# A change to a kernel

A Trainium2 kernel in Tile for eight cores. Each change is traced through the code before it is run; then its result is given, and at the end why.

## The inputs

From the reference program:

~~~python
kernel_name = 'mk_prb_d1_jaxref_r4_a6d52a'
~~~

The reference program's inputs, by name, type and shape, before any split over the cores:

~~~text
L0_attn_x: bfloat16 [1, 4096, 256]
L0_attn_Wq: bfloat16 [256, 256]
L0_attn_bq: bfloat16 [256]
L0_attn_Wk: bfloat16 [256, 256]
L0_attn_bk: bfloat16 [256]
L0_attn_Wv: bfloat16 [256, 256]
L0_attn_bv: bfloat16 [256]
L0_attn_Wo: bfloat16 [256, 256]
L0_attn_bo: bfloat16 [256]
L0_attn_gamma: bfloat16 [256]
L0_attn_beta: bfloat16 [256]
L0_attn_W1: bfloat16 [256, 1024]
L0_attn_b1: bfloat16 [1024]
L0_attn_W2: bfloat16 [1024, 256]
L0_attn_b2: bfloat16 [256]
L0_ffn_gate_w: bfloat16 [8, 256]
L0_ffn_gate_b: bfloat16 [8]
L0_ffn_up_w: bfloat16 [8, 816, 256]
L0_ffn_up_b: bfloat16 [8, 816]
L0_ffn_gp_w: bfloat16 [8, 816, 256]
L0_ffn_gp_b: bfloat16 [8, 816]
L0_ffn_down_w: bfloat16 [8, 256, 816]
L0_ffn_down_b: bfloat16 [8, 256]
~~~

## The kernel

This version passes the check below. Lines that stand in the diff are not repeated here, as marked.

~~~python
# ... lines 1 to 11 stand in the diff
    nc = tc.nc
    x = ins["L0_attn_x"][0]
# ... lines 14 to 65 stand in the diff
            u = cp.tile([128, 2, F], BF, name=f"uT{e}")
            d = cp.tile([128, 7, D], BF, name=f"dT{e}")
            nc.sync.dma_start_transpose(out=g[:], in_=ins["L0_ffn_gp_w"][e])
            nc.sync.dma_start_transpose(out=u[:], in_=ins["L0_ffn_up_w"][e])
            nc.sync.dma_start_transpose(out=d[:, 0:6, :], in_=ins["L0_ffn_down_w"][e][:, 0:768])
# ... lines 71 to 121 stand in the diff
            for i in range(n):
# ... lines 123 to 143 stand in the diff
            for t in range(4):
                nc.tensor.transpose(p[:, t * 128:(t + 1) * 128], xn[:, t, k * 128:(k + 1) * 128], ident[:])
# ... lines 146 to 196 stand in the diff
                for h in range(8):
                    nc.tensor.transpose(p[:, h * 128:(h + 1) * 128], P[:, h, kt * 128:(kt + 1) * 128], ident[:])
                nc.vector.tensor_copy(PT[:, kt, :, :], p[:].rearrange("p (h q) -> p h q", h=8))
            O = ps()
            for h in range(8):
                for kt in range(2):
                    nc.tensor.matmul(O[:, h * 33:(h + 1) * 33], PT[:, kt, h, :], v[:, t + kt, h, :],
                                     start=kt == 0, stop=kt == 1)
            Ov = O[:, 0:264].rearrange("p (h d) -> p h d", h=8)
            rc = wp.tile([128, 8, 1], FP, name="rc")
            nc.vector.reciprocal(rc[:], Ov[:, :, 32:33])
            o = wp.tile([128, 8, 32], BF, name="o")
            nc.vector.tensor_tensor(out=o[:], in0=Ov[:, :, 0:32], in1=rc[:].broadcast_to([128, 8, 32]), op=ALU.mult)
            oT = wp.tile([128, 2, 128], BF, name="oT")
            p = psb()
            of = o[:].rearrange("p h d -> p (h d)")
            for k in range(2):
                nc.tensor.transpose(p[:, k * 128:(k + 1) * 128], of[:, k * 128:(k + 1) * 128], ident[:])
# ... lines 215 to 312 stand in the diff
            (recv,) = cc.sems
            cc.remote_dma_broadcast_einops(ev, fin[:].rearrange("p t d -> p (t d)"), remote_sem=recv, repeat="R p f -> S p R f")
            cc.wait_inc(recv, 16, acquire=[every[:]])
        nc.sync.dma_start(out=out[:, :].rearrange("(r t p) d -> p r t d", r=8, p=128), in_=every[:])
~~~

## The check

Each version is built for the chip and then run in the instruction-level simulator with its race detector on. The run must end, and the outputs must be finite and agree with the reference within bounds. A version can fail by a data race, a semaphore race, a deadlock, NaN or inf, wrong values, a read of memory that it has not written, or a refusal by the build. The simulator fills memory that was never written with NaN and refuses most reads of bytes that still belong to an earlier tile. Tile gives a tile its slot at its first write; tiles of one tag take their slots in the order in which the code first writes them, while other ready work may be reordered; a deadlock over slots is found when the kernel is built.

## Change 1, to the kernel above

~~~diff
--- before.py
+++ after.py
@@ -1,11 +1,17 @@
 import concourse.bass as bass
 from concourse import mybir
+from concourse.dve_ops import TENSOR_MUL_SAT
 FP = mybir.dt.float32
 BF = mybir.dt.bfloat16
+I32 = mybir.dt.int32
+I16 = mybir.dt.int16
+U32 = mybir.dt.uint32
 ACT = mybir.ActivationFunctionType
 ALU = mybir.AluOpType
 AX = mybir.AxisListType
+ENG = mybir.EngineType
 NEG = -1e30
+BIG = 3.0e38
 def input_shard_spec():
     return {}
 def kernel(tc, ins, outs):
@@ -14,52 +20,55 @@
     out = outs[0][0]
     D, T, E, F, FF = 256, 512, 8, 816, 1024
     scale = 32.0 ** -0.5
+    why = "the core index is in range(8)"
     with tc.sbuf_pool(name="const", bufs=1) as cp, \
          tc.sbuf_pool(name="work", bufs=2) as wp, \
-         tc.psum_pool(name="psS", bufs=1) as psS, \
+         tc.psum_pool(name="psS", bufs=2) as psS, \
          tc.psum_pool(name="psM", bufs=4) as psM:
+        def ps():
+            return psM.tile([128, 512], FP, name="mm", tag="mm")
+        def psb():
+            return psM.tile([128, 1024], BF, name="mmb", tag="mm")
         pid_s = nc.sync.partition_id()
         own = cp.tile([128, 4, D], BF, name="x_own")
         halo = cp.tile([128, D], BF, name="x_halo")
+        lstart = nc.s_assert_within(pid_s * T - (pid_s > 0) * 64, 0, 4032, skip_runtime_bounds_check_because=why)
+        rstart = nc.s_assert_within(pid_s * T + T - (pid_s > 6) * 64, 0, 4032, skip_runtime_bounds_check_because=why)
         nc.sync.dma_start(out=own[:], in_=x[bass.ds(pid_s * T, T), :].rearrange("(t p) d -> p t d", p=128))
-        lstart = nc.s_assert_within(pid_s * T - (pid_s > 0) * 64, 0, 4032, skip_runtime_bounds_check_because="the core index is in range(8)")
-        rstart = nc.s_assert_within(pid_s * T + T - (pid_s > 6) * 64, 0, 4032, skip_runtime_bounds_check_because="the core index is in range(8)")
         nc.sync.dma_start(out=halo[0:64, :], in_=x[bass.ds(lstart, 64), :])
         nc.sync.dma_start(out=halo[64:128, :], in_=x[bass.ds(rstart, 64), :])
-        wq = cp.tile([128, 2, D], BF, name="wq")
-        wk = cp.tile([128, 2, D], BF, name="wk")
-        wv = cp.tile([128, 2, D], BF, name="wv")
-        wo = cp.tile([128, 2, D], BF, name="wo")
-        for t, n in ((wq, "Wq"), (wk, "Wk"), (wv, "Wv"), (wo, "Wo")):
-            nc.scalar.dma_start(out=t[:], in_=ins["L0_attn_" + n][:, :].rearrange("(k p) n -> p k n", p=128))
+        W = {}
+        for n in ("Wk", "Wq", "Wv", "Wo"):
+            W[n] = cp.tile([128, 2, D], BF, name=n)
+            nc.sync.dma_start(out=W[n][:], in_=ins["L0_attn_" + n][:, :].rearrange("(k p) n -> p k n", p=128))
+        wq, wk, wv, wo = W["Wq"], W["Wk"], W["Wv"], W["Wo"]
         w1 = cp.tile([128, 2, FF], BF, name="w1")
         w2 = cp.tile([128, 8, D], BF, name="w2")
-        nc.scalar.dma_start(out=w1[:], in_=ins["L0_attn_W1"][:, :].rearrange("(k p) n -> p k n", p=128))
-        nc.scalar.dma_start(out=w2[:], in_=ins["L0_attn_W2"][:, :].rearrange("(k p) n -> p k n", p=128))
-        rows = cp.tile([1, 3, D], BF, name="rows")
-        for i, n in enumerate(("bv", "bo", "b2")):
-            nc.scalar.dma_start(out=rows[:, i, :], in_=ins["L0_attn_" + n][None, :])
-        gbrow = cp.tile([1, E], BF, name="gbrow")
-        nc.scalar.dma_start(out=gbrow[:], in_=ins["L0_ffn_gate_b"][None, :])
-        gw = cp.tile([E, D], BF, name="gw")
-        nc.scalar.dma_start(out=gw[:], in_=ins["L0_ffn_gate_w"][:, :])
-        db = cp.tile([E, D], BF, name="db")
-        nc.scalar.dma_start(out=db[:], in_=ins["L0_ffn_down_b"][:, :])
-        brow = cp.tile([16, 128], BF, name="brow")
-        nc.scalar.dma_start(out=brow[0:2, :], in_=ins["L0_attn_bq"][:].rearrange("(a b) -> a b", b=128))
-        nc.scalar.dma_start(out=brow[2:4, :], in_=ins["L0_attn_bk"][:].rearrange("(a b) -> a b", b=128))
-        nc.scalar.dma_start(out=brow[4:6, :], in_=ins["L0_attn_gamma"][:].rearrange("(a b) -> a b", b=128))
-        nc.scalar.dma_start(out=brow[6:8, :], in_=ins["L0_attn_beta"][:].rearrange("(a b) -> a b", b=128))
-        nc.scalar.dma_start(out=brow[8:16, :], in_=ins["L0_attn_b1"][:].rearrange("(a b) -> a b", b=128))
-        mrow = cp.tile([112, 128], BF, name="mrow")
+        RQ, RK, RV, RG, RB, R1, RD, RGW, RGP = 0, 2, 4, 6, 8, 10, 18, 34, 50
+        brow = cp.tile([128, 128], BF, name="brow")
+        nc.gpsimd.memset(brow[:], 0.0)
+        def row(eng, at, n, src):
+            eng.dma_start(out=brow[at:at + n, :], in_=src)
+        two = "(a b) -> a b"
+        row(nc.scalar, RQ, 2, ins["L0_attn_bq"][:].rearrange(two, b=128))
+        row(nc.scalar, RK, 2, ins["L0_attn_bk"][:].rearrange(two, b=128))
+        row(nc.scalar, RGW, 16, ins["L0_ffn_gate_w"][:, :].rearrange("e (k b) -> (e k) b", b=128))
+        row(nc.scalar, RV, 2, ins["L0_attn_bv"][:].rearrange(two, b=128))
+        row(nc.gpsimd, RG, 2, ins["L0_attn_gamma"][:].rearrange(two, b=128))
+        row(nc.gpsimd, RB, 2, ins["L0_attn_beta"][:].rearrange(two, b=128))
+        row(nc.gpsimd, R1, 8, ins["L0_attn_b1"][:].rearrange(two, b=128))
+        row(nc.gpsimd, RD, 16, ins["L0_ffn_down_b"][:, :].rearrange("e (k b) -> (e k) b", b=128))
         gpb, upb = ins["L0_ffn_gp_b"], ins["L0_ffn_up_b"]
-        nc.scalar.dma_start(out=mrow[0:48, :], in_=gpb[:, 0:768].rearrange("e (m b) -> e m b", b=128))
-        nc.scalar.dma_start(out=mrow[48:56, :], in_=gpb[:, 688:816])
-        nc.scalar.dma_start(out=mrow[56:104, :], in_=upb[:, 0:768].rearrange("e (m b) -> e m b", b=128))
-        nc.scalar.dma_start(out=mrow[104:112, :], in_=upb[:, 688:816])
-        gb_bc = cp.tile([128, 2, D], BF, name="gb_bc")
-        nc.scalar.dma_start(out=gb_bc[:, 0, :], in_=ins["L0_attn_gamma"][None, :].broadcast_to([128, D]))
-        nc.scalar.dma_start(out=gb_bc[:, 1, :], in_=ins["L0_attn_beta"][None, :].broadcast_to([128, D]))
+        row(nc.gpsimd, RGP, 48, gpb[:, 0:768].rearrange("e (m b) -> e m b", b=128))
+        row(nc.gpsimd, RGP + 48, 8, gpb[:, 688:816])
+        ubr = cp.tile([128, F], BF, name="ubr")
+        nc.gpsimd.memset(ubr[:], 0.0)
+        nc.gpsimd.dma_start(out=ubr[0:E, :], in_=upb[:, :])
+        bc = cp.tile([128, 4, D], BF, name="bc")
+        for i, n in enumerate(("gamma", "beta", "b2", "bo")):
+            nc.gpsimd.dma_start(out=bc[:, i, :], in_=ins["L0_attn_" + n][None, :].broadcast_to([128, D]))
+        gbb = cp.tile([128, 1, E], BF, name="gbb")
+        nc.scalar.dma_start(out=gbb[:, 0, :], in_=ins["L0_ffn_gate_b"][None, :].broadcast_to([128, E]))
         gT, uT, dT = [], [], []
         for e in range(E):
             g = cp.tile([128, 2, F], BF, name=f"gT{e}")
@@ -71,51 +80,50 @@
             nc.sync.dma_start_transpose(out=d[:, 6:7, :], in_=ins["L0_ffn_down_w"][e][:, 688:816])
             nc.gpsimd.memset(d[0:80, 6, :], 0.0)
             gT.append(g); uT.append(u); dT.append(d)
+            if e == 0:
+                nc.sync.dma_start(out=w1[:], in_=ins["L0_attn_W1"][:, :].rearrange("(k p) n -> p k n", p=128))
+                nc.sync.dma_start(out=w2[:], in_=ins["L0_attn_W2"][:, :].rearrange("(k p) n -> p k n", p=128))
         ident = cp.tile([128, 128], BF, name="ident")
         nc.gpsimd.memset(ident[:], 0.0)
         nc.gpsimd.affine_select(out=ident[:], in_=ident[:], compare_op=ALU.not_equal, fill=1.0,
                                 base=0, pattern=[[-1, 128]], channel_multiplier=1)
-        ones = cp.tile([1, 128], BF, name="ones")
+        ones = cp.tile([128, 128], BF, name="ones")
         nc.gpsimd.memset(ones[:], 1.0)
-        eps = cp.tile([128, 1], FP, name="eps")
-        nc.gpsimd.memset(eps[:], 1e-5)
+        zero = cp.tile([128, 128], BF, name="zero")
+        nc.gpsimd.memset(zero[:], 0.0)
+        mhalf = cp.tile([128, 8], FP, name="mhalf")
+        nc.gpsimd.memset(mhalf[:], -0.5)
+        tri = cp.tile([128, 128], BF, name="tri")
+        nc.gpsimd.memset(tri[:], 1.0)
+        nc.gpsimd.affine_select(out=tri[:], in_=tri[:], compare_op=ALU.is_ge, fill=0.0,
+                                base=0, pattern=[[1, 128]], channel_multiplier=-1)
         masks = cp.tile([128, 3, 256], BF, name="masks")
-        nc.gpsimd.memset(masks[:, 1, :], 0.0)
-        nc.gpsimd.affine_select(out=masks[:, 1, :], in_=masks[:, 1, :], compare_op=ALU.is_ge, fill=NEG,
-                                base=0, pattern=[[1, 256]], channel_multiplier=-1)
-        nc.gpsimd.affine_select(out=masks[:, 1, :], in_=masks[:, 1, :], compare_op=ALU.is_ge, fill=NEG,
-                                base=128, pattern=[[-1, 256]], channel_multiplier=1)
+        nc.gpsimd.memset(masks[:], 0.0)
+        for i in range(3):
+            nc.gpsimd.affine_select(out=masks[:, i, :], in_=masks[:, i, :], compare_op=ALU.is_ge, fill=NEG,
+                                    base=0, pattern=[[1, 256]], channel_multiplier=-1)
+            nc.gpsimd.affine_select(out=masks[:, i, :], in_=masks[:, i, :], compare_op=ALU.is_ge, fill=NEG,
+                                    base=128, pattern=[[-1, 256]], channel_multiplier=1)
         tab = cp.tile([128, 9, 64], BF, name="tab")
         nc.gpsimd.memset(tab[:], 0.0)
         nc.gpsimd.memset(tab[:, 0, :], NEG)
         nc.gpsimd.memset(tab[:, 8, :], NEG)
-        pid_v = nc.vector.partition_id()
-        nc.vector.tensor_copy(masks[:, 0, :], masks[:, 1, :])
-        nc.vector.tensor_copy(masks[:, 2, :], masks[:, 1, :])
-        nc.vector.tensor_tensor(out=masks[:, 0, 0:64], in0=masks[:, 1, 0:64],
+        pid_v = nc.gpsimd.partition_id()
+        nc.gpsimd.tensor_tensor(out=masks[:, 0, 0:64], in0=masks[:, 0, 0:64],
                                 in1=tab[:, bass.ds(pid_v, 1), :], op=ALU.add)
-        nc.vector.tensor_tensor(out=masks[:, 2, 192:256], in0=masks[:, 1, 192:256],
+        nc.gpsimd.tensor_tensor(out=masks[:, 2, 192:256], in0=masks[:, 2, 192:256],
                                 in1=tab[:, bass.ds(pid_v + 1, 1), :], op=ALU.add)
-        def ps():
-            return psM.tile([128, 512], FP, name="mm", tag="mm")
-        def psb():
-            return psM.tile([128, 1024], BF, name="mmb", tag="mm")
-        bcol = cp.tile([128, 16], FP, name="bcol")
-        p = psb()
-        nc.tensor.transpose(p[:, 0:16], brow[:], ident[0:16, 0:16])
-        nc.vector.tensor_copy(bcol[:], p[:, 0:16])
-        mcol = cp.tile([128, 112], FP, name="mcol")
-        p = psb()
-        nc.tensor.transpose(p[:, 0:112], mrow[:], ident[0:112, 0:112])
-        nc.vector.tensor_copy(mcol[:], p[:, 0:112])
-        gwT = cp.tile([128, 2, E], BF, name="gwT")
-        p = psb()
-        for k in range(2):
-            nc.tensor.transpose(p[:, k * E:(k + 1) * E], gw[:, k * 128:(k + 1) * 128], ident[0:E, 0:E])
-        nc.vector.tensor_copy(gwT[:], p[:, 0:2 * E].rearrange("p (k e) -> p k e", k=2))
-        def mbias(e, which, m):
-            c = 56 * which + (e * 6 + m if m < 6 else 48 + e)
-            return mcol[:, c:c + 1]
+        iota = cp.tile([128, 1024], I16, name="iota")
+        nc.gpsimd.iota(iota[:], pattern=[[1, 1024]], base=0, channel_multiplier=0)
+        iota8 = cp.tile([128, 1, E], FP, name="iota8")
+        nc.gpsimd.iota(iota8[:], pattern=[[0, 1], [1, E]], base=0, channel_multiplier=0, allow_small_or_imprecise_dtypes=True)
+        iotap = cp.tile([128, 1], FP, name="iotap")
+        nc.gpsimd.iota(iotap[:], pattern=[[0, 1]], base=0, channel_multiplier=1, allow_small_or_imprecise_dtypes=True)
+        yT = []
+        for e in range(3):
+            yT.append(cp.tile([128, 2, 512], BF, name=f"yT{e}"))
+            nc.gpsimd.memset(yT[e][:], 0.0)
+        yT = [yT[e % 3] for e in range(E)]
         def ln_stats(src, n, nm):
             st = wp.tile([128, n, 6], FP, name="st" + nm)
             mv = wp.tile([128, n, 2], FP, name="mv" + nm)
@@ -123,21 +131,21 @@
                 nc.vector.bn_stats(out=st[:, i, :], in_=src(i))
                 nc.vector.bn_aggr(out=mv[:, i, :], in_=st[:, i, :])
             rs = wp.tile([128, n], FP, name="rs" + nm)
-            nc.scalar.activation(rs[:], mv[:, :, 1], ACT.Ln, bias=eps[:])
-            nc.scalar.activation(rs[:], rs[:], ACT.Exp, scale=-0.5)
+            nc.gpsimd.tensor_scalar(rs[:], mv[:, :, 1], 1e-5, None, ALU.add)
+            nc.gpsimd.tensor_tensor(out=rs[:], in0=rs[:], in1=mhalf[:, 0:n], op=ALU.pow)
             return mv, rs
         mv, rs = ln_stats(lambda i: own[:, i, :] if i < 4 else halo[:], 5, "1")
         xn = cp.tile([128, 5, D], BF, name="xn")
-        xn32 = cp.tile([128, 4, D], FP, name="xn32")
-        xlo = cp.tile([128, 4, D], BF, name="xlo")
         for i in (4, 0, 1, 2, 3):
             src = own[:, i, :] if i < 4 else halo[:]
             nc.vector.tensor_scalar(xn[:, i, :], src, mv[:, i, 0:1], rs[:, i:i + 1], ALU.subtract, ALU.mult)
-            if i < 4:
-                nc.gpsimd.tensor_scalar(xn32[:, i, :], src, mv[:, i, 0:1], rs[:, i:i + 1], ALU.subtract, ALU.mult)
-                nc.gpsimd.tensor_tensor(out=xlo[:, i, :], in0=xn32[:, i, :], in1=xn[:, i, :], op=ALU.subtract)
+        xT = cp.tile([128, 2, 512], BF, name="xT")
+        for k in range(2):
+            p = psb()
+            for t in range(4):
+                nc.tensor.transpose(p[:, t * 128:(t + 1) * 128], own[:, t, k * 128:(k + 1) * 128], ident[:])
+            nc.scalar.copy(xT[:, k, :], p[:, 0:512])
         xnT = cp.tile([128, 2, 640], BF, name="xnT")
-        xloT = cp.tile([128, 2, 512], BF, name="xloT")
         for k in range(2):
             p = psb()
             nc.tensor.transpose(p[:, 512:640], xn[:, 4, k * 128:(k + 1) * 128], ident[:])
@@ -146,51 +154,157 @@
             nc.vector.tensor_copy(xnT[:, k, 64:576], p[:, 0:512])
             nc.vector.tensor_copy(xnT[:, k, 0:64], p[:, 512:576])
             nc.vector.tensor_copy(xnT[:, k, 576:640], p[:, 576:640])
-        for k in range(2):
-            p = psb()
-            for t in range(4):
-                nc.tensor.transpose(p[:, t * 128:(t + 1) * 128], xlo[:, t, k * 128:(k + 1) * 128], ident[:])
-            nc.scalar.copy(xloT[:, k, :], p[:, 0:512])
+        bcol = cp.tile([128, 128], FP, name="bcol")
+        bcolb = cp.tile([128, 128], BF, name="bcolb")
+        p = psb()
+        nc.tensor.transpose(p[:, 0:128], brow[:], ident[:])
+        nc.vector.tensor_copy(bcol[:], p[:, 0:128])
+        nc.vector.tensor_copy(bcolb[:], p[:, 0:128])
+        def col(r):
+            return bcol[:, r:r + 1]
+        gwT = bcolb[:, RGW:RGW + 16].rearrange("p (e k) -> p k e", k=2)
         qT = cp.tile([128, 2, 512], BF, name="qT")
         kT = cp.tile([128, 2, 640], BF, name="kT")
         for m in range(2):
-            p = ps()
-            for k in range(2):
-                nc.tensor.matmul(p[:], wq[:, k, m * 128:(m + 1) * 128], xnT[:, k, 64:576], start=k == 0, stop=k == 1)
-            nc.scalar.activation(qT[:, m, :], p[:], ACT.Identity, bias=bcol[:, m:m + 1])
             for c0, c1 in ((0, 512), (512, 640)):
                 p = ps()
                 for k in range(2):
                     nc.tensor.matmul(p[:, 0:c1 - c0], wk[:, k, m * 128:(m + 1) * 128], xnT[:, k, c0:c1], start=k == 0, stop=k == 1)
-                nc.scalar.activation(kT[:, m, c0:c1], p[:, 0:c1 - c0], ACT.Identity, bias=bcol[:, 2 + m:3 + m])
+                nc.scalar.activation(kT[:, m, c0:c1], p[:, 0:c1 - c0], ACT.Identity, bias=col(RK + m))
+            p = ps()
+            for k in range(2):
+                nc.tensor.matmul(p[:], wq[:, k, m * 128:(m + 1) * 128], xnT[:, k, 64:576], start=k == 0, stop=k == 1)
+            nc.scalar.activation(qT[:, m, :], p[:], ACT.Identity, bias=col(RQ + m))
         v = cp.tile([128, 5, 8, 33], BF, name="v")
         nc.gpsimd.memset(v[:, :, :, 32:33], 1.0)
         for j in range(5):
             p = ps()
             for k in range(2):
-                nc.tensor.matmul(p[:, 0:D], xnT[:, k, j * 128:(j + 1) * 128], wv[:, k, :], start=k == 0, stop=False)
-            nc.tensor.matmul(p[:, 0:D], ones[:], rows[:, 0, :], start=False, stop=True)
+                nc.tensor.matmul(p[:, 0:D], xnT[:, k, j * 128:(j + 1) * 128], wv[:, k, :], start=k == 0, stop=k == 1)
             nc.vector.tensor_copy(v[:, j, :, 0:32], p[:, 0:D].rearrange("p (h d) -> p h d", h=8))
+        lg = cp.tile([128, 4, E], FP, name="lg")
+        p = ps()
+        for t in range(4):
+            for k in range(2):
+                nc.tensor.matmul(p[:, t * E:(t + 1) * E], xT[:, k, t * 128:(t + 1) * 128], gwT[:, k, :],
+                                 start=k == 0, stop=k == 1)
+        for k in range(2):
+            nc.tensor.matmul(p[:, 32:40], ones[:], gwT[:, k, :], start=k == 0, stop=k == 1)
+        G = cp.tile([128, 1, E], FP, name="G")
+        nc.vector.tensor_copy(G[:, 0, :], p[:, 32:40])
+        nc.vector.tensor_tensor(out=lg[:], in0=G[:].broadcast_to([128, 4, E]), in1=mv[:, 0:4, 0:1].broadcast_to([128, 4, E]), op=ALU.mult)
+        nc.vector.tensor_tensor(out=lg[:], in0=p[:, 0:32].rearrange("p (t e) -> p t e", t=4), in1=lg[:], op=ALU.subtract)
+        rs3 = rs[:].rearrange("p (t o) -> p t o", o=1)[:, 0:4, :]
+        nc.vector.tensor_tensor(out=lg[:], in0=lg[:], in1=rs3.broadcast_to([128, 4, E]), op=ALU.mult)
+        nc.vector.tensor_tensor(out=lg[:], in0=lg[:], in1=gbb[:].broadcast_to([128, 4, E]), op=ALU.add)
+        top = cp.tile([128, 4, 8], FP, name="top")
+        idx = cp.tile([128, 4, 8], U32, name="idx")
+        for t in range(4):
+            nc.vector.max(out=top[:, t, :], in_=lg[:, t, :])
+            nc.vector.max_index(idx[:, t, :], top[:, t, :], lg[:, t, :])
+        ex = cp.tile([128, 4, E], FP, name="ex")
+        nc.vector.tensor_tensor(out=ex[:], in0=top[:], in1=top[:, :, 0:1].broadcast_to([128, 4, E]), op=ALU.subtract)
+        nc.scalar.activation(ex[:], ex[:], ACT.Exp)
+        Z = cp.tile([128, 4], FP, name="Z")
+        nc.vector.tensor_reduce(out=Z[:], in_=ex[:], axis=AX.X, op=ALU.add)
+        nc.vector.scalar_tensor_tensor(Z[:], Z[:], 1e-20, ex[:, :, 0], ALU.mult, ALU.add)
+        nc.vector.tensor_tensor(out=Z[:], in0=Z[:], in1=ex[:, :, 1], op=ALU.add)
+        nc.vector.reciprocal(Z[:], Z[:])
+        meta = cp.tile([128, 2, 4, 3], BF, name="meta")
+        for r in range(2):
+            for t in range(4):
+                nc.gpsimd.memset(meta[:, r, t, 0:1], 128.0 * t)
+            nc.gpsimd.tensor_copy(meta[:, r, :, 1], iotap[:].broadcast_to([128, 4]))
+            nc.vector.tensor_tensor(out=meta[:, r, :, 2], in0=ex[:, :, r], in1=Z[:], op=ALU.mult)
+        idf = cp.tile([128, 4, 2], FP, name="idf")
+        nc.vector.tensor_copy(idf[:], idx[:, :, 0:2])
+        M = cp.tile([128, 2, 4, E], FP, name="M")
+        L = cp.tile([128, 2, 4, E], FP, name="L")
+        i8 = iota8[:].broadcast_to([128, 4, E])
+        for r in range(2):
+            ir = idf[:, :, r:r + 1].broadcast_to([128, 4, E])
+            nc.vector.tensor_tensor(out=M[:, r], in0=i8, in1=ir, op=ALU.is_equal)
+            nc.vector.tensor_tensor(out=L[:, r], in0=i8, in1=ir, op=ALU.is_gt)
+        sel = cp.tile([128, 2, 4, E], BF, name="sel")
+        nc.vector.tensor_tensor(out=sel[:, 0], in0=M[:, 0], in1=M[:, 1], op=ALU.add)
+        nc.vector.tensor_tensor(out=sel[:, 1], in0=L[:, 0], in1=L[:, 1], op=ALU.add)
+        p = ps()
+        pos_ps = p[:, 0:32].rearrange("p (t e) -> p t e", t=4)
+        nc.tensor.matmul(p[:, 0:32], tri[:], sel[:, 0].rearrange("p t e -> p (t e)"), start=True, stop=False, skip_group_check=True)
+        for s in range(1, 4):
+            nc.tensor.matmul(p[:, s * E:32], ones[:], sel[:, 0, 0:4 - s].rearrange("p t e -> p (t e)"),
+                             start=False, stop=s == 3, skip_group_check=True)
+        p2 = ps()
+        for r in range(2):
+            for t in range(4):
+                nc.tensor.matmul(p2[:, r * E:(r + 1) * E], ones[:], sel[:, r, t, :], start=t == 0, stop=t == 3)
+        cnt = cp.tile([128, 2, E], I32, name="cnt")
+        nc.vector.tensor_scalar(cnt[:, 0, :], p2[:, 0:E], 1.0, None, ALU.max)
+        nc.vector.tensor_copy(cnt[:, 1, :], p2[:, E:2 * E])
+        pos = cp.tile([128, 4, E], FP, name="pos")
+        posl = cp.tile([128, 4, E], FP, name="posl")
+        nc.vector.tensor_copy(pos[:], pos_ps)
+        nc.vector.tensor_tensor(out=posl[:], in0=pos[:], in1=sel[:, 0], op=ALU.mult)
+        nc.vector.tensor_scalar(posl[:], posl[:], -1.0, None, ALU.add)
+        offb = p2[:, E:2 * E].rearrange("p (o e) -> p o e", o=1).broadcast_to([128, 4, E])
+        nc.vector.tensor_tensor(out=pos[:], in0=offb, in1=pos[:], op=ALU.add)
+        gp = cp.tile([128, 2, 4], FP, name="gp")
+        for r in range(2):
+            nc.vector.tensor_tensor(out=M[:, r], in0=M[:, r], in1=pos[:], op=ALU.mult)
+            nc.vector.tensor_reduce(out=gp[:, r], in_=M[:, r], axis=AX.X, op=ALU.add)
+        nc.vector.tensor_scalar(gp[:], gp[:], -1.0, None, ALU.add)
+        hints = "an expert gets at most one slot per token"
+        offs = [nc.values_load(cnt[0:1, 1, e:e + 1], engines=[ENG.Pool], min_val=0, max_val=1024,
+                               skip_runtime_bounds_check_because=hints) for e in range(E)]
+        for eng, et in ((nc.tensor, ENG.PE), (nc.scalar, ENG.Activation), (nc.vector, ENG.DVE)):
+            for e in range(E):
+                n = nc.values_load(cnt[0:1, 0, e:e + 1], engines=[et], min_val=1, max_val=512,
+                                   skip_runtime_bounds_check_because=hints)
+                eng.move_shape([eng.shape_register(e)], [[(1, n)]])
+                if et == ENG.PE:
+                    eng.move_shape([eng.shape_register(8 + e)], [[(0, n)]])
+                if et == ENG.Activation:
+                    eng.move_shape([eng.shape_register(8 + e)], [[(1, n), (512, 7)]])
+        def pe(ap, e):
+            return ap.shape_from_register(nc.tensor.shape_register(e))
+        def ac(ap, e):
+            return ap.shape_from_register(nc.scalar.shape_register(e))
+        def dv(ap, e):
+            return ap.shape_from_register(nc.vector.shape_register(e))
+        bow = cp.tile([128, D], FP, name="bow")
+        p = ps()
+        for k in range(2):
+            nc.tensor.matmul(p[:, 0:D], bcolb[:, RV + k:RV + k + 1].broadcast_to([128, 128]), wo[:, k, :], start=k == 0, stop=k == 1)
+        nc.vector.tensor_tensor(out=bow[:], in0=p[:, 0:D], in1=bc[:, 3, :], op=ALU.add)
+        nc.gpsimd.tensor_tensor(out=bc[:, 2, :], in0=bc[:, 2, :], in1=bc[:, 1, :], op=ALU.add)
+        res = cp.tile([128, 4, D], FP, name="res")
+        xres = cp.tile([128, 4, D], FP, name="xres")
+        for t in range(4):
+            nc.gpsimd.tensor_tensor(out=res[:, t, :], in0=xn[:, t, :], in1=bow[:], op=ALU.add)
+            nc.gpsimd.tensor_tensor(out=xres[:, t, :], in0=own[:, t, :], in1=bc[:, 2, :], op=ALU.add)
         x1pre = cp.tile([128, 4, D], FP, name="x1pre")
-        for t in range(4):
-            S = psS.tile([128, 4, 512], FP, name="S")
+        z = cp.tile([128, 4, D], BF, name="z")
+        for t in range(4):
             mi = 0 if t == 0 else (2 if t == 3 else 1)
-            for b in range(4):
-                nc.tensor.matmul(S[:, b, :], ident[:], masks[:, mi:mi + 1, :].broadcast_to([128, 2, 256]), start=True, stop=False,
-                                 skip_group_check=True)
-            for h in range(8):
-                b, o = h % 4, h // 4
-                nc.tensor.matmul(S[:, b, o * 256:(o + 1) * 256], qT[32 * b:32 * b + 32, o, t * 128:(t + 1) * 128],
-                                 kT[32 * b:32 * b + 32, o, t * 128:t * 128 + 256], start=False, stop=True,
-                                 skip_group_check=True)
-            mx = wp.tile([128, 8], FP, name="mx")
-            nc.vector.tensor_reduce(out=mx[:], in_=S[:].rearrange("p b (o n) -> p (b o) n", o=2), axis=AX.X, op=ALU.max)
-            nc.vector.tensor_scalar(mx[:], mx[:], -scale, None, ALU.mult)
             P = wp.tile([128, 8, 256], BF, name="P")
-            for h in range(8):
-                b, o = h % 4, h // 4
-                nc.scalar.activation(P[:, h, :], S[:, b, o * 256:(o + 1) * 256], ACT.Exp,
-                                     bias=mx[:, b * 2 + o:b * 2 + o + 1], scale=scale)
+            mx = wp.tile([128, 2, 4], FP, name="mx")
+            for bp in range(2):
+                S = psS.tile([128, 2, 512], FP, name="S")
+                for b in range(2):
+                    nc.tensor.matmul(S[:, b, :], ident[:], masks[:, mi:mi + 1, :].broadcast_to([128, 2, 256]), start=True, stop=False,
+                                     skip_group_check=True)
+                for o in range(2):
+                    for b in range(2):
+                        r = 32 * (2 * bp + b)
+                        nc.tensor.matmul(S[:, b, o * 256:(o + 1) * 256], qT[r:r + 32, o, t * 128:(t + 1) * 128],
+                                         kT[r:r + 32, o, t * 128:t * 128 + 256], start=False, stop=True,
+                                         skip_group_check=True)
+                nc.vector.tensor_reduce(out=mx[:, bp, :], in_=S[:].rearrange("p b (o n) -> p (b o) n", o=2), axis=AX.X, op=ALU.max)
+                nc.vector.tensor_scalar(mx[:, bp, :], mx[:, bp, :], -scale, None, ALU.mult)
+                for b in range(2):
+                    for o in range(2):
+                        nc.scalar.activation(P[:, o * 4 + 2 * bp + b, :], S[:, b, o * 256:(o + 1) * 256], ACT.Exp,
+                                             bias=mx[:, bp, b * 2 + o:b * 2 + o + 1], scale=scale)
             PT = wp.tile([128, 2, 8, 128], BF, name="PT")
             for kt in range(2):
                 p = psb()
@@ -215,98 +329,95 @@
             nc.vector.tensor_copy(oT[:], p[:, 0:256].rearrange("p (k q) -> p k q", k=2))
             p = ps()
             for k in range(2):
-                nc.tensor.matmul(p[:, 0:D], oT[:, k, :], wo[:, k, :], start=k == 0, stop=False)
-            nc.tensor.matmul(p[:, 0:D], ones[:], rows[:, 1, :], start=False, stop=True)
-            nc.vector.tensor_tensor(out=x1pre[:, t, :], in0=p[:, 0:D], in1=xn[:, t, :], op=ALU.add)
-        mv2, rs2 = ln_stats(lambda i: x1pre[:, i, :], 4, "2")
-        z = cp.tile([128, 4, D], BF, name="z")
-        x1 = cp.tile([128, 4, D], FP, name="x1")
-        acc = cp.tile([128, 4, D], FP, name="acc")
+                nc.tensor.matmul(p[:, 0:D], oT[:, k, :], wo[:, k, :], start=k == 0, stop=k == 1)
+            nc.vector.tensor_tensor(out=x1pre[:, t, :], in0=p[:, 0:D], in1=res[:, t, :], op=ALU.add)
+            mv2, rs2 = ln_stats(lambda i: x1pre[:, t, :], 1, "2")
+            nc.vector.tensor_scalar(z[:, t, :], x1pre[:, t, :], mv2[:, 0, 0:1], rs2[:, 0:1], ALU.subtract, ALU.mult)
+            x1 = wp.tile([128, D], FP, name="x1")
+            nc.gpsimd.tensor_tensor(out=x1[:], in0=z[:, t, :], in1=bc[:, 0, :], op=ALU.mult)
+            nc.gpsimd.tensor_tensor(out=xres[:, t, :], in0=x1[:], in1=xres[:, t, :], op=ALU.add)
         x1T = cp.tile([128, 2, 512], BF, name="x1T")
-        for t in range(4):
-            nc.vector.tensor_scalar(z[:, t, :], x1pre[:, t, :], mv2[:, t, 0:1], rs2[:, t:t + 1], ALU.subtract, ALU.mult)
-            nc.gpsimd.tensor_tensor(out=x1[:, t, :], in0=z[:, t, :], in1=gb_bc[:, 0, :], op=ALU.mult)
-            nc.gpsimd.tensor_tensor(out=x1[:, t, :], in0=x1[:, t, :], in1=gb_bc[:, 1, :], op=ALU.add)
-            nc.gpsimd.tensor_tensor(out=x1[:, t, :], in0=x1[:, t, :], in1=own[:, t, :], op=ALU.add)
         for k in range(2):
             p = psb()
             for t in range(4):
                 nc.tensor.transpose(p[:, t * 128:(t + 1) * 128], z[:, t, k * 128:(k + 1) * 128], ident[:])
-            nc.vector.tensor_scalar(x1T[:, k, :], p[:, 0:512], bcol[:, 4 + k:5 + k], bcol[:, 6 + k:7 + k], ALU.mult, ALU.add)
-        lg = cp.tile([128, 4, E], FP, name="lg")
-        p = ps()
-        for t in range(4):
-            for k in range(2):
-                nc.tensor.matmul(p[:, t * E:(t + 1) * E], xnT[:, k, 64 + t * 128:64 + (t + 1) * 128], gwT[:, k, :],
-                                 start=k == 0, stop=False)
-                nc.tensor.matmul(p[:, t * E:(t + 1) * E], xloT[:, k, t * 128:(t + 1) * 128], gwT[:, k, :],
-                                 start=False, stop=False)
-            nc.tensor.matmul(p[:, t * E:(t + 1) * E], ones[:], gbrow[:], start=False, stop=True)
-        m1 = cp.tile([128, 4, 1], FP, name="m1")
-        pv = p[:, 0:32].rearrange("p (t e) -> p t e", t=4)
-        nc.vector.tensor_reduce(out=m1[:, :, 0], in_=pv, axis=AX.X, op=ALU.max)
-        nc.vector.tensor_tensor(out=lg[:], in0=pv, in1=m1[:].broadcast_to([128, 4, E]), op=ALU.subtract)
-        ex = cp.tile([128, 4, E], FP, name="ex")
-        nc.scalar.activation(ex[:], lg[:], ACT.Exp)
-        Z = cp.tile([128, 4], FP, name="Z")
-        nc.vector.tensor_reduce(out=Z[:], in_=ex[:], axis=AX.X, op=ALU.add)
-        nc.vector.tensor_scalar(Z[:], Z[:], 1e-20, None, ALU.mult)
-        eq1 = cp.tile([128, 4, E], FP, name="eq1")
-        l2 = cp.tile([128, 4, E], FP, name="l2")
-        nc.vector.tensor_scalar(eq1[:], lg[:], 0.0, None, ALU.is_ge)
-        nc.vector.scalar_tensor_tensor(l2[:], eq1[:], -1e30, lg[:], ALU.mult, ALU.add)
-        m2 = cp.tile([128, 4, 1], FP, name="m2")
-        nc.vector.tensor_reduce(out=m2[:, :, 0], in_=l2[:], axis=AX.X, op=ALU.max)
-        nc.vector.tensor_tensor(out=l2[:], in0=l2[:], in1=m2[:].broadcast_to([128, 4, E]), op=ALU.is_equal)
-        nc.vector.tensor_tensor(out=l2[:], in0=l2[:], in1=eq1[:], op=ALU.add)
-        nc.vector.tensor_tensor(out=ex[:], in0=ex[:], in1=l2[:], op=ALU.mult)
-        Zs = cp.tile([128, 4, 1], FP, name="Zs")
-        nc.vector.tensor_reduce(out=Zs[:, :, 0], in_=ex[:], axis=AX.X, op=ALU.add)
-        nc.vector.tensor_tensor(out=Zs[:, :, 0], in0=Zs[:, :, 0], in1=Z[:], op=ALU.add)
-        nc.vector.reciprocal(Zs[:], Zs[:])
-        comb = cp.tile([128, 4, E], FP, name="comb")
-        nc.vector.tensor_tensor(out=comb[:], in0=ex[:], in1=Zs[:].broadcast_to([128, 4, E]), op=ALU.mult)
-        combb = cp.tile([128, 4, E], BF, name="combb")
-        nc.vector.tensor_copy(combb[:], comb[:])
-        combT = cp.tile([E, 512], BF, name="combT")
-        p = psb()
-        for t in range(4):
-            nc.tensor.transpose(p[0:E, t * 128:(t + 1) * 128], combb[:, t, :], ident[:])
-        nc.vector.tensor_copy(combT[:], p[0:E, 0:512])
+            nc.vector.tensor_scalar(x1T[:, k, :], p[:, 0:512], col(RG + k), col(RB + k), ALU.mult, ALU.add)
         hT = cp.tile([128, 8, 512], BF, name="hT")
         for m in range(8):
             p = ps()
             for k in range(2):
                 nc.tensor.matmul(p[:], w1[:, k, m * 128:(m + 1) * 128], x1T[:, k, :], start=k == 0, stop=k == 1)
-            nc.scalar.activation(hT[:, m, :], p[:], ACT.Gelu, bias=bcol[:, 8 + m:9 + m])
+            nc.scalar.activation(hT[:, m, :], p[:], ACT.Gelu, bias=col(R1 + m))
         for t in range(4):
             p = ps()
             for k in range(8):
-                nc.tensor.matmul(p[:, 0:D], hT[:, k, t * 128:(t + 1) * 128], w2[:, k, :], start=k == 0, stop=False)
-            nc.tensor.matmul(p[:, 0:D], ones[:], rows[:, 2, :], start=False, stop=False)
-            nc.tensor.matmul(p[:, 0:D], combT[:, t * 128:(t + 1) * 128], db[:], start=False, stop=True)
-            nc.vector.tensor_tensor(out=acc[:, t, :], in0=p[:, 0:D], in1=x1[:, t, :], op=ALU.add)
+                nc.tensor.matmul(p[:, 0:D], hT[:, k, t * 128:(t + 1) * 128], w2[:, k, :], start=k == 0, stop=k == 7)
+            nc.vector.tensor_tensor(out=xres[:, t, :], in0=p[:, 0:D], in1=xres[:, t, :], op=ALU.add)
+        Yp = cp.tile([128, 2, 1536], BF, name="Yp")
         for e in range(E):
+            Pe = wp.tile([128, 4, 512], BF, name="Pe")
+            for t in range(4):
+                nc.vector.tensor_scalar(dv(Pe[:, t, :], e), dv(iota[:, 0:512], e), posl[:, t, e:e + 1], None, ALU.is_equal)
+            xg = wp.tile([128, 2, 512], BF, name="xg")
+            for k in range(2):
+                p = ps()
+                for t in range(4):
+                    nc.tensor.matmul(pe(p[:], e), xn[:, t, k * 128:(k + 1) * 128], pe(Pe[:, t, :], e), start=t == 0, stop=t == 3)
+                nc.scalar.activation(ac(xg[:, k, :], e), ac(p[:], e), ACT.Copy)
             hh = wp.tile([128, 7, 512], BF, name="hh")
             for m in range(7):
                 c0 = m * 128 if m < 6 else 688
                 pg, pu = ps(), ps()
                 for k in range(2):
-                    nc.tensor.matmul(pg[:], gT[e][:, k, c0:c0 + 128], xnT[:, k, 64:576], start=k == 0, stop=k == 1)
+                    nc.tensor.matmul(pe(pg[:], e), gT[e][:, k, c0:c0 + 128], pe(xg[:, k, :], e), start=k == 0, stop=k == 1)
+                gs = wp.tile([128, 512], BF, name="gs", bufs=3)
+                r = RGP + (e * 6 + m if m < 6 else 48 + e)
+                nc.scalar.activation(ac(gs[:], e), ac(pg[:], e), ACT.Identity, bias=col(r))
+                nc.tensor.matmul(pe(pu[:], e), ubr[:, c0:c0 + 128], pe(ident[:, e:e + 1].broadcast_to([128, 512]), 8 + e) if False else
+                                 ident[:, e:e + 1].broadcast_to([128, 512]).shape_from_register(nc.tensor.shape_register(8 + e)), start=True, stop=False)
                 for k in range(2):
-                    nc.tensor.matmul(pu[:], uT[e][:, k, c0:c0 + 128], xnT[:, k, 64:576], start=k == 0, stop=k == 1)
-                gs = wp.tile([128, 512], BF, name="gs")
-                nc.scalar.activation(gs[:], pg[:], ACT.Identity, bias=mbias(e, 0, m))
-                pr = wp.tile([128, 512], BF, name="pr")
-                nc.vector.scalar_tensor_tensor(pr[:], pu[:], mbias(e, 1, m), gs[:], ALU.add, ALU.mult)
-                nc.scalar.activation(hh[:, m, :], pr[:], ACT.Silu)
-            for t in range(4):
+                    nc.tensor.matmul(pe(pu[:], e), uT[e][:, k, c0:c0 + 128], pe(xg[:, k, :], e), start=False, stop=k == 1)
+                nc.vector.custom_op(TENSOR_MUL_SAT, out=dv(hh[:, m, :], e), in0=dv(pu[:], e), in1=dv(gs[:], e), s0=BIG, s1=-BIG)
+            nc.scalar.activation(ac(hh[:], 8 + e), ac(hh[:], 8 + e), ACT.Silu)
+            for k in range(2):
                 p = ps()
                 for m in range(7):
-                    nc.tensor.matmul(p[:, 0:D], hh[:, m, t * 128:(t + 1) * 128], dT[e][:, m, :], start=m == 0, stop=m == 6)
-                nc.vector.scalar_tensor_tensor(acc[:, t, :], p[:, 0:D], comb[:, t, e:e + 1], acc[:, t, :], ALU.mult, ALU.add)
+                    nc.tensor.matmul(pe(p[:], e), dT[e][:, m, k * 128:(k + 1) * 128], pe(hh[:, m, :], e), start=m == 0, stop=m == 6)
+                nc.vector.tensor_scalar(dv(yT[e][:, k, :], e), dv(p[:], e), col(RD + 2 * e + k), None, ALU.add)
+            nc.gpsimd.tensor_copy(Yp[:, :, bass.ds(offs[e], 512)], yT[e][:])
+        pm = ps()
+        nc.tensor.matmul(pm[:, 0:32], zero[:], ident[:, 0:32], start=True, stop=False, skip_group_check=True)
+        for r in range(2):
+            for t in range(4):
+                P2 = wp.tile([128, 1024], BF, name="P2")
+                nc.vector.tensor_scalar(P2[:], iota[:], gp[:, r, t:t + 1], None, ALU.is_equal)
+                for c in range(8):
+                    nc.tensor.matmul(pm[:, c * 4:c * 4 + 3], P2[:, c * 128:(c + 1) * 128], meta[:, r, t, :],
+                                     start=False, stop=(r, t) == (1, 3), skip_group_check=True)
+        ms = cp.tile([128, 8, 4], FP, name="ms")
+        nc.vector.tensor_copy(ms[:, :, 0:3], pm[:, 0:32].rearrange("p (c f) -> p c f", c=8)[:, :, 0:3])
+        nc.vector.tensor_tensor(out=ms[:, :, 3], in0=ms[:, :, 0], in1=ms[:, :, 1], op=ALU.add)
+        C = cp.tile([128, 8, 512], BF, name="C")
+        for c in range(8):
+            nc.vector.tensor_scalar(C[:, c, :], iota[:, 0:512], ms[:, c, 3:4], ms[:, c, 2:3], ALU.is_equal, ALU.mult)
+        yn = cp.tile([128, 8, D], BF, name="yn")
+        for h in range(2):
+            p = psb()
+            for c in range(4):
+                for k in range(2):
+                    nc.tensor.transpose(p[:, (c * 2 + k) * 128:(c * 2 + k + 1) * 128],
+                                        Yp[:, k, (h * 4 + c) * 128:(h * 4 + c + 1) * 128], ident[:])
+            pv = p[:].rearrange("p (c d) -> p c d", c=4)
+            if h == 0:
+                nc.vector.tensor_copy(yn[:, 0:4, :], pv)
+            else:
+                nc.scalar.copy(yn[:, 4:8, :], pv)
         fin = cp.tile([128, 4, D], BF, name="fin")
-        nc.vector.tensor_copy(fin[:], acc[:])
+        for t in range(4):
+            p = ps()
+            for c in range(8):
+                nc.tensor.matmul(p[:, 0:D], C[:, c, t * 128:(t + 1) * 128], yn[:, c, :], start=c == 0, stop=c == 7)
+            nc.vector.tensor_tensor(out=fin[:, t, :], in0=p[:, 0:D], in1=xres[:, t, :], op=ALU.add)
         every = cp.tile([128, 8, 4, D], BF, name="every")
         ev = every[:].rearrange("p r t d -> p r (t d)")
         with tc.collective(replica_groups=[list(range(8))], shared_outs=[every[:]], sems=1) as cc:
~~~

### Trace

1. Hunks in order.
   - Header: new names `TENSOR_MUL_SAT`, I32, I16, U32, ENG, BIG.
   - Pools and loads: `psS` goes to bufs=2. The weight loads move to the sync queue, all bias rows go into one `brow` [128,128], and `ubr`, `bc`, `gbb` are new.
   - Constants: `zero`, `mhalf`, `tri`, `iota`, `iota8`, `iotap` and three `yT` are new. The masks are built on GpSimd.
   - Layer norm: `rs` by GpSimd `pow`. `xT` replaces `xlo`, `xn32`, `xloT`.
   - Projections lose the bias matmuls. Routing moves before attention with `top`, `idx`, `M`, `L`, `sel`, `cnt`, `pos`, `posl`, `gp`, and counts go into registers.
   - Attention: scores in two-bank `S` tiles, residual in `res` and `xres`, second norm per tile.
   - Experts: gather by one-hot `Pe`, register-shaped operands, results into `Yp`, then combination by `P2`, `C`, `yn` into `fin`.

2. PSUM. `S` is [128,2,512] fp32, 4 KiB or two banks, and two buffers take four banks. The `mm` tag has four 2 KiB slots. The sum is eight banks, all that exist.
   Routing holds `p` and `p2` together, and an expert holds `pg` and `pu`. `pm` is held through eight `P2` steps with no other `mm` tile in between. Four slots suffice.

3. Rows of `brow`: q 0-1, k 2-3, v 4-5, gamma 6-7, beta 8-9, b1 10-17, down bias 18-33, gate 34-49, gp 50-97 and 98-105. None overlap, and the memset fills 106-127 before the full transpose. `gwT` reads column 34+2e+k through "p (e k) -> p k e", which matches the "(e k) b" load.

4. Are the logits the same? `p[:,0:32]` is x·g, and `p[:,32:40]` with `ones` is the column sum of g, `G`. The code forms (x·g − mean·G)·rs + gate bias, which equals the product with normalised x. Each group's start=True clears bits, not data, of groups already closed, as the Trainium skill's PSUM page states. The earlier results therefore stand.

5. Slot numbers. `tri` keeps column ≥ partition, so it gives an inclusive count in a tile. For s=1, columns 8:32 receive tiles 0..2; for s=3, columns 24:32 receive tile 0. Tile 3 thus gains tiles 2, 1, 0.
   `posl` is −1 for tokens not chosen, which no `iota` value equals. `L` marks experts above the token's choice, so `cnt[:,1,e]` counts assignments to smaller experts. `gp` is offset plus position minus one, in 0..1023.

6. Can `Yp` hold unwritten bytes where it is read? Expert 0 writes 0:512. Each later one writes offs:offs+512, and offs grows by at most 512 per expert. The last covers through 1023. The greatest offset, 1024, ends at 1536, the tile's width.
   Later experts overwrite the stale tails of earlier ones, in code order as writes to one tile. `yT` is zeroed first, and its tails hold finite values of expert e−3. An empty expert has n=1, and its column is overwritten or lies at 1024. Coverage is complete.

7. Do partial tiles `xg`, `gs`, `hh` leak NaN? The writers use n columns from register e, and the readers use the same e. `hh` through register 8+e covers (1,n),(512,7), exactly the seven written strips. The `if False else` argument is never evaluated, and its else branch gives a step-0 moving operand selecting row e of `ubr`.
   `hh` strip 6 repeats columns 688..767, where `d[0:80,6,:]` is zero.

8. Algebra. Softmax rows sum to one, so the v bias passes as bv·Wo, in `bow` with bo. `xres` is own + b2 + beta + z·gamma + MLP. The down bias is added in `yT` and weighted by `C`. This matches the removed sum.

9. Operand rules. GpSimd compute touches only SBUF in the new lines (`Yp`, `yT`, `res`, `xres`, `meta`, `rs` among them). Each DVE line has one PSUM tensor input: `offb` with `pos`, `pu` with `gs`, `p` with `res`. The Trainium skill does not say how `TENSOR_MUL_SAT` is checked.

10. Does everything fit? Growth is large, so sum SBUF bytes per partition. Const tiles of the new version:
    - own 2048, halo 512, W 4096, w1 4096, w2 4096, brow 256, ubr 1632, bc 2048, gbb 32: 18816.
    - gT 26112, uT 26112, dT 28672: 80896, running 99712.
    - ident, ones, zero, tri 1024; masks 1536, tab 1152, iota 2048, yT 6144, small 96: running about 111700.
    - xn 2560, xT 2048, xnT 2560, bcol 512, bcolb 256, qT 2048, kT 2560, v 2640: about 126900.
    - routing tiles about 1700; bow 1024, res, xres and x1pre 12288, z 2048, x1T 2048, hT 8192: about 154200.
    - Yp 6144, ms 128, C 8192, yn 4096, fin 2048, every 16384: about 191200.

11. Work tiles at two buffers: P 8192, PT 8192, o and oT 2048, x1 2048, Pe 8192, xg 4096, hh 14336, P2 4096; gs at three, 3072. About 54300. The total is near 245000 bytes. The Trainium skill's SBUF page gives 224 KiB active and about 208 KiB usable, 212992 bytes. The excess is about 32 KB, and even 229376 is passed.

12. Does the old kernel fit by this count? Const about 168200 (with xn32 4096, acc 4096, every 16384) and work about 37500 give some 205700, under about 208 KiB. The count agrees with a version that passes.

13. Could tiles share room by lifetime? `const` has bufs=1 and each tile its own name, so each name is its own slot, reserved at its largest size. `hT`, `C` and `every` do not share a tag. Reuse of dead tiles across tags would save the build, and the printed lines ask for none.

14. Weighing: routing, coverage and PSUM close. The space total exceeds the partition by some 32 KB and would be met at the build, before any run. The forecast is a refusal for lack of SBUF; the remaining doubt is whether the allocator reuses dead const tiles.

Verdict before the run: the build refuses it (chance of passing: 40 in 100).

### Result

The version was refused by the build.

~~~text
ValueError: Not enough space for pool "work" with 53.75 kb per partition, max_allocated=0 in MemoryType.SB. There was 21.15625 kb per partition left
Pool allocated at kernel.py:31
~~~

## Trying a fix

Steps 10 and 11 found this. "work" asks for 53.75 kb where "const" leaves 21.15625, so 32.59375 kb must go. Tags shared by tiles with disjoint lifetimes supply it and keep the gather, its buffer counts and every loop, which fewer buffers would not.

~~~diff
--- before.py
+++ after.py
@@ -283,9 +283,9 @@
             nc.gpsimd.tensor_tensor(out=res[:, t, :], in0=xn[:, t, :], in1=bow[:], op=ALU.add)
             nc.gpsimd.tensor_tensor(out=xres[:, t, :], in0=own[:, t, :], in1=bc[:, 2, :], op=ALU.add)
-        x1pre = cp.tile([128, 4, D], FP, name="x1pre")
-        z = cp.tile([128, 4, D], BF, name="z")
+        x1pre = cp.tile([128, 4, D], FP, name="x1pre", tag="x1pre_yn")
+        z = cp.tile([128, 4, D], BF, name="z", tag="z_fin")
         for t in range(4):
             mi = 0 if t == 0 else (2 if t == 3 else 1)
-            P = wp.tile([128, 8, 256], BF, name="P")
+            P = wp.tile([128, 8, 256], BF, name="P", tag="P_Pe")
             mx = wp.tile([128, 2, 4], FP, name="mx")
             for bp in range(2):
@@ -306,5 +306,5 @@
                         nc.scalar.activation(P[:, o * 4 + 2 * bp + b, :], S[:, b, o * 256:(o + 1) * 256], ACT.Exp,
                                              bias=mx[:, bp, b * 2 + o:b * 2 + o + 1], scale=scale)
-            PT = wp.tile([128, 2, 8, 128], BF, name="PT")
+            PT = wp.tile([128, 2, 8, 128], BF, name="PT", tag="PT_hh")
             for kt in range(2):
                 p = psb()
@@ -343,5 +343,5 @@
                 nc.tensor.transpose(p[:, t * 128:(t + 1) * 128], z[:, t, k * 128:(k + 1) * 128], ident[:])
             nc.vector.tensor_scalar(x1T[:, k, :], p[:, 0:512], col(RG + k), col(RB + k), ALU.mult, ALU.add)
-        hT = cp.tile([128, 8, 512], BF, name="hT")
+        hT = cp.tile([128, 8, 512], BF, name="hT", tag="hT_C")
         for m in range(8):
             p = ps()
@@ -356,8 +356,8 @@
         Yp = cp.tile([128, 2, 1536], BF, name="Yp")
         for e in range(E):
-            Pe = wp.tile([128, 4, 512], BF, name="Pe")
+            Pe = wp.tile([128, 4, 512], BF, name="Pe", tag="P_Pe")
             for t in range(4):
                 nc.vector.tensor_scalar(dv(Pe[:, t, :], e), dv(iota[:, 0:512], e), posl[:, t, e:e + 1], None, ALU.is_equal)
-            xg = wp.tile([128, 2, 512], BF, name="xg")
+            xg = wp.tile([128, 2, 512], BF, name="xg", tag="xg_P2")
             for k in range(2):
                 p = ps()
@@ -365,5 +365,5 @@
                     nc.tensor.matmul(pe(p[:], e), xn[:, t, k * 128:(k + 1) * 128], pe(Pe[:, t, :], e), start=t == 0, stop=t == 3)
                 nc.scalar.activation(ac(xg[:, k, :], e), ac(p[:], e), ACT.Copy)
-            hh = wp.tile([128, 7, 512], BF, name="hh")
+            hh = wp.tile([128, 7, 512], BF, name="hh", tag="PT_hh")
             for m in range(7):
                 c0 = m * 128 if m < 6 else 688
@@ -390,5 +390,5 @@
         for r in range(2):
             for t in range(4):
-                P2 = wp.tile([128, 1024], BF, name="P2")
+                P2 = wp.tile([128, 1024], BF, name="P2", tag="xg_P2")
                 nc.vector.tensor_scalar(P2[:], iota[:], gp[:, r, t:t + 1], None, ALU.is_equal)
                 for c in range(8):
@@ -398,8 +398,8 @@
         nc.vector.tensor_copy(ms[:, :, 0:3], pm[:, 0:32].rearrange("p (c f) -> p c f", c=8)[:, :, 0:3])
         nc.vector.tensor_tensor(out=ms[:, :, 3], in0=ms[:, :, 0], in1=ms[:, :, 1], op=ALU.add)
-        C = cp.tile([128, 8, 512], BF, name="C")
+        C = cp.tile([128, 8, 512], BF, name="C", tag="hT_C")
         for c in range(8):
             nc.vector.tensor_scalar(C[:, c, :], iota[:, 0:512], ms[:, c, 3:4], ms[:, c, 2:3], ALU.is_equal, ALU.mult)
-        yn = cp.tile([128, 8, D], BF, name="yn")
+        yn = cp.tile([128, 8, D], BF, name="yn", tag="x1pre_yn")
         for h in range(2):
             p = psb()
@@ -413,5 +413,5 @@
             else:
                 nc.scalar.copy(yn[:, 4:8, :], pv)
-        fin = cp.tile([128, 4, D], BF, name="fin")
+        fin = cp.tile([128, 4, D], BF, name="fin", tag="z_fin")
         for t in range(4):
             p = ps()
~~~

The work pairs save 8, 8 and 4 kb, leaving 33.75. The const pairs save 8, 4 and 2 kb, leaving 35.15625 free, so 1.40625 kb remains. Each first tile has its last reader in code before its partner's first write, so no slot cycle arises. The main risk is a fault that the build refusal hid, in the register shapes, the custom op or the routing. Chance of passing: 77 in 100.

The patched version passed the check.

The run confirms that the patched version fits SBUF and passes the whole check; it was not run on a chip. The patch cures the fault: six pairs of tiles share real slots. The forecast's remainder of 1.40625 kb is arithmetic that the run does not print, and no pair was tested alone. Given up is possible overlap, such as early `Pe` writes while `P` is still read. `x1T` could also take the slot of `xT`.

## Why change 1 failed

The rule, from the Trainium skill's SBUF page and the message: the slots of all SBUF pools open at one time must together fit one partition, about 208 KiB. In `const`, with bufs=1, each name defaults to its own tag, so a tile whose last use is long past still holds its bytes.

Before the change the same one-slot-per-name layout fitted, because its two pools came to 206848 bytes against about 208 KiB. No sharing of slots protected it, only some 6 KB of room.

On a chip. The build refuses this version, so no program exists and nothing reaches a chip.

The trace in hindsight. Steps 10, 11 and 13 decided it: one slot per name in `const`, and a sum far past the limit. The message bears out the const sum to within about 160 bytes.

Step 11's "About 54300" leaves out the small tiles; the pool is 55040. Its 245000 is likewise low: this count gives about 246200, an excess of about 33200 bytes. Step 12's "Const about 168200" recounts to 169088 and its "work about 37500" to 37760. The total is 206848, not "some 205700", still under the limit.

The first result settles step 14's doubt: the allocator did not reuse dead const tiles without a shared tag. The refused build could not test the steps on routing, PSUM and coverage. The patched version changes only tags and passes the check, so steps 2, 5 and 6 hold as far as the check reaches.

Step 1's "all bias rows go into one `brow`" is too wide: the up bias goes to `ubr`, `b2` and `bo` to `bc`, and the gate bias to `gbb`. Its weight loads do not all move to the sync queue either, since the gate weight is loaded into `brow` from `nc.scalar`. Neither slip bears on the sum.

To carry over. When a change adds large tiles to a pool, add up all pools open at that time in bytes per partition, small padded tiles included, against about 208 KiB. Count each tag, or each untagged name, once at its largest tile and multiply by its buffers.
